# A change to a kernel

A Trainium2 kernel in raw Bass. Each change is traced through the code before it is run; then its result is given, and at the end why.

## The kernel

This version passes the check below. Parts that the changes do not touch are left out, as marked.

~~~python
import concourse.bass as bass
from concourse import mybir
from collections import namedtuple
from contextlib import ExitStack
F32 = mybir.dt.float32
BF16 = mybir.dt.bfloat16
U32 = mybir.dt.uint32
ALU = mybir.AluOpType
ACT = mybir.ActivationFunctionType
AX = mybir.AxisListType
BATCH, SEQ, D = 4, 256, 128
CTX_D = 64
# ... lines 13 to 15 left out
TILES = BATCH * SEQ // P
# ... lines 17 to 30 left out
W128 = ["cls_q", "cls_k", "cls_v", "cls_o", "loc_q", "loc_k", "loc_v", "loc_o",
        "self_q", "self_k", "self_v", "cross_q", "self_o", "lnz", "dt", "wy", "yact", "enc_q", "enc_o"]
W64 = ["cross_k", "cross_v", "enc_k", "enc_v"]
COLS = ["loc_q", "loc_k", "self_q", "self_k", "cross_q", "cross_k", "enc_q", "enc_k", "cls_q", "cls_k",
        "lnz", "dt", "wy", "yact", "h0", "g_sio", "g_ffn", "fc0", "fc1", "fc2", "fc3",
# ... lines 36 to 59 left out
class Job:
    def __init__(self, kind, b, name, qT, kvT, rows, w, cols, vrow, out=None, first=None):
        self.kind, self.b, self.name = kind, b, name
        self.qT, self.kvT, self.rows = qT, kvT, rows
        self.w, self.cols, self.vrow = w, cols, vrow
# ... lines 65 to 69 left out
def memory(nc, ctx):
# ... lines 71 to 80 left out
    m.bank = [ctx.enter_context(nc.psum_tensor(f"bank{i}", [P, 512], F32)) for i in range(8)]
    m.w128 = sb("w128", [P, len(W128), D])
# ... lines 83 to 85 left out
    m.cols = sb("cols", [P, len(COLS)])
# ... lines 87 to 131 left out
def col(m, name):
    return m.cols[:, COLS.index(name):COLS.index(name) + 1]
# ... lines 134 to 137 left out
def w128(m, name):
    return m.w128[:, W128.index(name), :]
# ... lines 140 to 149 left out
def chain(engine, sem, count=None):
# ... lines 151 to 156 left out
class ClassToken:
    def __init__(self, nc, m, dram, ctx):
# ... lines 159 to 169 left out
        self.uses = [(slot, "cls", i) for i, slot in enumerate(S_CLS[2:])]
# ... lines 171 to 182 left out
    def sync(self, sp, slot):
        m, dram = self.m, self.dram
        if slot == 0:
            sp.dma_start(m.xT[0][:, :], dram["xT"]).then_inc(self.in_x, 16)
            sp.dma_start(m.w128[:, :, :], dram["w128"]).then_inc(self.in_w, 16)
            sp.dma_start(m.cols[:, HEAD_COLS:], dram["cols"][:, HEAD_COLS:]).then_inc(self.in_c, 16)
            by_head = dram["cols"].rearrange("(d g h) c -> g d h c", d=HD, g=2)
            for g in range(2):
                sp.dma_start(m.cols[P // 2 * g:P // 2 * (g + 1), 0:HEAD_COLS], by_head[g, :, :, 0:HEAD_COLS]).then_inc(self.in_c, 16)
# ... lines 192 to 259 left out
    def tensor(self, pe, slot):
        m, t, B = self.m, self.nc.tensor, self.m.bank
# ... lines 262 to 265 left out
        if slot == S_CLS[0]:
            t.matmul(B[3][:, 0:BATCH], w128(m, "cls_q"), m.xT[0][:, 0:TOK:SEQ], start=True, stop=True).then_inc(self.s_q, 1)
            for c in range(2):
                t.matmul(B[c][:, :], w128(m, "cls_k"), m.xT[0][:, 512 * c:512 * c + 512],
                         start=True, stop=True).then_inc(self.s_k, 1)
            for i in range(TILES):
                t.matmul(B[2 + 3 * (i // 4)][:, (i % 4) * D:(i % 4 + 1) * D], m.xT[0][:, i * P:(i + 1) * P],
                         w128(m, "cls_v"), start=True, stop=True).then_inc(self.s_v, 1)
# ... lines 274 to 296 left out
        if slot == S_CLS[4]:
            pe.wait_ge(self.m1_read, self.m1_no["cls", 2])
            pe.wait_ge(self.s_cxe, 1)
            for b in range(BATCH):
                ins = t.matmul(B[7][0:1, b * D:(b + 1) * D], self.cc[:, b:b + 1], w128(m, "cls_o"), start=True, stop=True)
            ins.then_inc(self.m1_full, 1)
    def scalar(self, act, slot):
        m, s, B = self.m, self.nc.scalar, self.m.bank
        link = chain(act, self.achain, self.act_count)
        if slot == 0:
            act.wait_ge(self.in_c, 48)
            link(s.mul(m.qs_cols[:, :], m.cols[:, :], SCALE))
# ... lines 309 to 321 left out
    def vector(self, dve, slot):
        m, v, B = self.m, self.nc.vector, self.m.bank
        link = chain(dve, m.dve_done, m.dve_count)
        if slot == 0:
# ... lines 326 to 328 left out
            for name in H128[0:2]:
                v.tensor_copy(half_dim_head(h128(m, name)), dim_half_head(w128(m, name))).then_inc(self.halves, 1)
        if slot == S_CLS[0] + 1:
            for name in H128[2:]:
                v.tensor_copy(half_dim_head(h128(m, name)), dim_half_head(w128(m, name))).then_inc(self.halves, 1)
# ... lines 334 to 384 left out
F_GATED = 8
# ... lines 386 to 415 left out
def keep_warm(nc, m, bank, times):
    for _ in range(times):
        nc.tensor.matmul(bank[:, :], m.identb[:, :], m.causal_qk[:, 0:4, :], start=True, stop=True)
# ... lines 419 to 432 left out
def attention_pipeline(nc, m, jobs, tag, max_banks, side=None, then=None, cleared=False, fill=16, dve_first=False, tight=False):
# ... lines 434 to 443 left out
    B = m.bank
# ... lines 445 to 449 left out
    out_no = {n: i for i, n in enumerate(outs)}
    masked = {FULL: [], CAUSAL: [(h, "pool") for h in range(HEADS)],
              LOCAL: [(h, ("pe", "pool", "pe", "dve")[h % 4]) for h in range(HEADS)]}
    def kept_by(engine, n, heads=HEADS):
# ... lines 454 to 456 left out
    scaled = [n for n in outs if jobs[n].out["xT"] is None]
# ... lines 458 to 463 left out
    m0_no = {(s, n): i for i, (_, s, n) in enumerate(m0)}
    m1_no = {(s, n): i for i, (_, s, n) in enumerate(m1)}
    with ctx:
# ... lines 467 to 503 left out
        def inside(slot, offset):
            for n, first in enumerate(start):
# ... lines 506 to 524 left out
        def _(sp):
            for slot in range(slots):
# ... lines 527 to 531 left out
                for step, (offset, _) in enumerate(S_STACK):
# ... lines 533 to 540 left out
        def _(pool):
# ... lines 542 to 593 left out
            for slot in range(slots):
# ... lines 595 to 601 left out
                for step, offset in enumerate(S_PARTS):
# ... lines 603 to 606 left out
                if n is not None and jobs[n].out:
                    i = out_no[n]
                    w = 2 * QT if n in scaled else QT
                    pool.wait_ge(var_ready, i + 1)
                    if n in scaled:
                        scaled_variance(nc, m.veps[:, QT:2 * QT], m.mv[:, 0:QT, 1], MOE_EPS).then_inc(veps_ready, 1)
                    g.tensor_scalar(m.veps[:, 0:QT], m.mv[:, 0:QT, 1], LN_EPS, None, ALU.add).then_inc(veps_ready, 1)
                    pool.wait_ge(veps_ready, i + 1 + sum(k <= n for k in scaled))
# ... lines 615 to 620 left out
        def _(pe):
            t = nc.tensor
            for slot in range(slots):
# ... lines 624 to 672 left out
                if n is not None:
                    pe.wait_ge(m0_read, m0_no["ott", n])
                    if steps[n] is not LAST:
                        keep_warm(nc, m, M0, F_OTT)
# ... lines 677 to 683 left out
                if n is not None and jobs[n].out:
                    pe.wait_ge(m0_read, m0_no["yt", n])
                    if steps[n] is not LAST:
                        keep_warm(nc, m, M0, F_YT)
# ... lines 688 to 695 left out
                if nm is not None:
# ... lines 697 to 700 left out
                    if r == 0:
                        if nm == 0:
                            pe.wait_ge(high_in, 1)
                        keep_warm(nc, m, MX[c % NMX], fill if nm == 0 else F_STACK)
                        pe.wait_ge(stack[nm % 4], 16 * TERMS * (nm // 4 + 1))
                    elif slot < S_HEAD:
                        keep_warm(nc, m, PV[0], F_FILL)
# ... lines 708 to 710 left out
                if nh is not None:
                    score_bank_free(pe, nh, h)
                    if h == 0:
                        keep_warm(nc, m, score_bank(nh, h), F_SHIFT)
# ... lines 715 to 775 left out
        def _(act):
            s = nc.scalar
            for slot in range(slots):
# ... lines 779 to 781 left out
                if n is not None:
# ... lines 783 to 786 left out
                    s.activation(m.qk32[n % 2][:, 0:SEQ], M0[:, 0:SEQ], ACT.Identity, bias=j.cols[0], scale=SCALE)
                    s.activation(m.qk32[n % 2][:, SEQ:2 * SEQ], M0[:, SEQ:2 * SEQ], ACT.Identity,
                                 bias=j.cols[1]).then_inc(m0_read, 1)
# ... lines 790 to 836 left out
        def _(dve):
# ... lines 838 to 856 left out
            for slot in range(slots):
# ... lines 858 to 917 left out
                if n is not None and jobs[n].out:
# ... lines 919 to 921 left out
                    if n in scaled:
# ... lines 923 to 952 left out
def layer0_attention(nc, m, dram):
    with ExitStack() as ctx:
# ... lines 955 to 958 left out
        for b in range(BATCH):
            j = Job(LOCAL, b, "local", m.xT[0], m.xT[0], P, (h128(m, "loc_q"), h128(m, "loc_k"), w128(m, "loc_v")),
                    (scol(m, "loc_q"), col(m, "loc_k")), row(m, "loc_v"),
                    out=dict(w=w128(m, "loc_o"), bias="loc_o", x=m.x[0], y=m.x[1], xT=m.xT[1], cls=True, wait=None))
            j.out_of = None
            jobs.append(j)
        for b in range(BATCH):
            j = Job(CAUSAL, b, "self", m.xT[1], m.xT[1], P, (h128(m, "self_q"), h128(m, "self_k"), w128(m, "self_v")),
# ... lines 967 to 969 left out
            j = Job(FULL, b, "cross", m.xT[1], m.ctxT, CTX_D, (h128(m, "cross_q"), h64(m, "cross_k"), w64(m, "cross_v")),
                    (scol(m, "cross_q"), col(m, "cross_k")), row(m, "cross_v"), first=True,
                    out=dict(w=w128(m, "self_o"), bias="self_o", x=m.x[1], y=m.x[2], xT=None, cls=False, wait=b + 1))
# ... lines 973 to 976 left out
def layer1_cross(nc, m, router, last_norm, top2):
    jobs = []
    for b in range(BATCH):
        j = Job(FULL, b, "enc", m.xT[1], m.ctxT, CTX_D, (h128(m, "enc_q"), h64(m, "enc_k"), w64(m, "enc_v")),
                (scol(m, "enc_q"), col(m, "enc_k")), row(m, "enc_v"),
                out=dict(w=w128(m, "enc_o"), bias="enc_o", x=m.x[1], y=m.x[2], xT=m.xT[0], cls=False, wait=None))
# ... lines 983 to 986 left out
def expert_choice(nc, m, dram, ctx, rec):
    part = Core()
    sem = lambda n: m.ctx.enter_context(nc.semaphore("moe_" + n))
    sb = lambda n, s, d=F32: ctx.enter_context(nc.sbuf_tensor("moe_" + n, s, d))
    B = m.bank
# ... lines 992 to 999 left out
    xnT = m.xT[0]
# ... lines 1001 to 1020 left out
    gate = sb("gate", [P, TILES, E0])
# ... lines 1022 to 1053 left out
    part.uses = ([(S_NORM_COL, "norm_col", 0)] + [(slot, "xs", k) for k, (slot, _, _) in enumerate(S_TURN)]
                 + [(slot, "routed", k) for k, (slot, _) in enumerate(S_ROUTED)])
# ... lines 1056 to 1143 left out
    def routed(bank, sequences, done):
        for b in sequences:
            ins = nc.tensor.matmul(bank[QUARTER * b:QUARTER * (b + 1), 0:SEQ], wr[:, :], xnT[:, b * SEQ:(b + 1) * SEQ], start=True, stop=True)
        ins.then_inc(done, 1)
    def tensor(pe, slot):
# ... lines 1149 to 1152 left out
        if slot in S_WARM:
            keep_warm(nc, m, B[0], S_WARM[slot])
        for k, (at, lo, hi) in enumerate(S_TURN):
# ... lines 1156 to 1159 left out
        for k, (at, sequences) in enumerate(S_ROUTED):
# ... lines 1161 to 1164 left out
    def tensor_on(pe):
        t = nc.tensor
        keep_warm(nc, m, B[0], F_LAST)
# ... lines 1168 to 1175 left out
        keep_warm(nc, m, B[7], F_ROUTE)
# ... lines 1177 to 1193 left out
        keep_warm(nc, m, B[7], F_EXPERT)
# ... lines 1195 to 1221 left out
        for r in range(PAIRS):
            if r >= 2:
                pe.wait_ge(h_in, r - 1)
            for half in range(2):
                keep_warm(nc, m, B[7], F_EXPERT)
# ... lines 1227 to 1244 left out
    def weighed_by_norm(bank, lo, hi):
        return nc.scalar.activation(xnT[:, lo * P:hi * P], bank[:, 0:(hi - lo) * P], ACT.Copy, scale=norm_col[:, :])
# ... lines 1247 to 1249 left out
    def scalar(act, slot):
# ... lines 1251 to 1255 left out
        for k, (at, lo, hi) in enumerate(S_TURN):
# ... lines 1257 to 1259 left out
        for k, (at, sequences) in enumerate(S_ROUTED):
# ... lines 1261 to 1264 left out
    def scalar_on(act):
# ... lines 1266 to 1271 left out
        s.activation(gate[:, :, :], lgT[:, :, :], ACT.Exp).then_inc(ex_in, 1)
# ... lines 1273 to 1287 left out
    def vector(dve, slot):
# ... lines 1289 to 1297 left out
        for i, at in enumerate(S_MERGE):
            if slot == at:
                draw(link, three, pooled[:, 0:CAP], three, i)
    def vector_on(dve):
# ... lines 1302 to 1315 left out
        for k, op in enumerate((ALU.is_gt, ALU.is_equal)):
# ... lines 1317 to 1354 left out
        def softmax():
            dve.wait_ge(ex_in, 1)
            link(v.tensor_reduce(red[:, :], gate[:, :, :], AX.X, ALU.add))
            link(v.reciprocal(inv[:, :], red[:, :]))
            link(v.tensor_tensor(gate[:, :, :], gate[:, :, :], inv[:, :].unsqueeze(2).broadcast_to([P, TILES, E0]), ALU.mult))
            link(v.tensor_scalar(pick[:, :, :], posT[:, :, :], 1.0, None, ALU.is_ge))
            link(v.tensor_tensor(gate[:, :, :], gate[:, :, :], pick[:, :, :], ALU.mult))
        def assigned():
            link(v.tensor_reduce(red[:, :], gate[:, :, :], AX.X, ALU.add))
# ... lines 1364 to 1366 left out
            link(v.tensor_tensor(gate[:, :, :], gate[:, :, :], inv[:, :].unsqueeze(2).broadcast_to([P, TILES, E0]), ALU.mult))
        def gate_terms():
            link(v.tensor_copy(gl[:, :, 0, :], gate[:, :, :]))
            link(v.tensor_tensor(grem[:, :, :], gate[:, :, :], gl[:, :, 0, :], ALU.subtract))
# ... lines 1371 to 1419 left out
                ins = v.bn_aggr(m.mv[:, i, :], m.stats[:, i, :])
            ins.then_inc(var_ready, 1)
        def norm_out(k):
            dve.wait_ge(var_ready, k + 1)
            dve.wait_ge(rms_ready, k + 1)
            for i in (2 * k, 2 * k + 1):
                ins = v.tensor_scalar(m.x[1][:, i, :], out_rows(i), m.mv[:, i, 0:1], m.rms[:, i:i + 1], ALU.subtract, ALU.mult)
            if k % 2:
                ins.then_inc(rec.xn_ready, 1)
        spread_of(0)
        spread_of(1)
        norm_out(0)
        spread_of(2)
        norm_out(1)
        spread_of(3)
        norm_out(2)
        norm_out(3)
        rec.vector_on(dve)
    part.sync, part.gpsimd, part.tensor, part.scalar, part.vector = sync, gpsimd, tensor, scalar, vector
    part.sync_on, part.gpsimd_on, part.tensor_on, part.scalar_on, part.vector_on = sync_on, gpsimd_on, tensor_on, scalar_on, vector_on
    return part
def recurrence(nc, m, dram, ctx):
    part = Core()
    sem = lambda n: m.ctx.enter_context(nc.semaphore("rec_" + n))
    sb = lambda n, s, d=F32: ctx.enter_context(nc.sbuf_tensor("rec_" + n, s, d))
    B = m.bank
    a = m.arena
    x3, xr = m.x[0], m.x[2]
    xnT, xn = m.xT[0], m.x[1]
    zg, fg, og, sg, h, yT = [a[:, 8192 + 1024 * i:9216 + 1024 * i] for i in range(6)]
    hid = [a[:, 14336:16384].rearrange("p (f t) -> p f t", f=FT), a[:, 12288:14336].rearrange("p (f t) -> p f t", f=FT)]
    sq = [m.qk32[i][:, :].rearrange("p (t d) -> p t d", d=D) for i in range(2)]
    sil = [m.hid[:, i, :] for i in range(2)]
    ndt = sb("ndt", [P, 1])
    table = sb("table", [P, 1])
    ms_ready, rs_ready, xn_ready, tr_mm, tr_in = [sem(n) for n in ("ms_ready", "rs_ready", "xn_ready", "tr_mm", "tr_in")]
    p_mm, p_in, sg_in, neg, h_ready, y_mm, y_in, yt_mm = [sem(n) for n in (
        "p_mm", "p_in", "sg_in", "neg", "h_ready", "y_mm", "y_in", "yt_mm")]
    ffn_mm, s_in, hid_in, out_mm, var_ready, rstd_ready, zf = [sem(n) for n in (
        "ffn_mm", "s_in", "hid_in", "out_mm", "var_ready", "rstd_ready", "zf")]
    xt_mm, xt_in, rest, ones_in = sem("xt_mm"), sem("xt_in"), sem("rest"), sem("ones_in")
    scaled_in, factors, zeroed = sem("scaled_in"), sem("factors"), sem("zeroed")
    part.xn_ready, part.hid = xn_ready, hid
    def tiles(c):
        return slice(4 * c, 4 * c + 4)
    def cols(c):
        return slice(512 * c, 512 * c + 512)
    def sync_on(sp):
        sp.dma_start(m.fcw[:, 0:4608], dram["last"]).then_inc(m.last_loaded, 16)
    def gpsimd_on(pool):
        g = nc.gpsimd
        def power(c, done, count):
            g.tensor_tensor(m.rstd[:, tiles(c)], m.veps[:, tiles(c)], m.eps[:, 0:1].broadcast_to([P, 4]), ALU.pow).then_inc(done, 1)
            pool.wait_ge(done, count)
        def rows_back():
            link = chain(pool, factors)
            link(g.tensor_scalar(m.rstd[:, :], m.mv[:, :, 1], LN_EPS, None, ALU.add))
            link(g.tensor_tensor(m.rstd[:, :], m.rstd[:, :], m.eps[:, 0:1].broadcast_to([P, TILES]), ALU.pow))
            link(g.tensor_tensor(m.rstd[:, :], m.rstd[:, :], m.veps[:, :], ALU.mult))
            link(g.tensor_tensor(m.rstd[:, :], m.rstd[:, :], m.rms[:, :], ALU.mult))
            for c in range(2):
                pool.wait_ge(xn_ready, c + 1)
                g.tensor_tensor(x3[:, tiles(c), :], xn[:, tiles(c), :], m.rstd[:, tiles(c)].unsqueeze(2).broadcast_to([P, 4, D]),
                                ALU.mult).then_inc(scaled_in, 1)
            pool.wait_ge(scaled_in, 2)
        rows_back()
        stack_rest(nc, m, rest, 0)
        g.memset(m.arena[:, 16384:20480], 0.0).then_inc(zeroed, 1)
        pool.wait_ge(zeroed, 1)
        for c in range(2):
            pool.wait_ge(ms_ready, c + 1)
            power(c, rs_ready, c + 1)
        stack_rest(nc, m, rest, 1)
        pool.wait_ge(rest, 2)
        pool.wait_ge(var_ready, 1)
        power(0, rstd_ready, 1)
    def tensor_on(pe):
        t = nc.tensor
        def transposed(c, count):
            pe.wait_ge(xn_ready, count)
# ... lines 1500 to 1509 stand in the diff
        def gated_back(c):
            pe.wait_ge(y_in, c + 1)
            for i in range(4):
                ins = t.transpose(B[c][:, i * P:(i + 1) * P], yT[:, 512 * c + i * P:512 * c + (i + 1) * P], m.ident[:, :])
            ins.then_inc(yt_mm, 1)
        def unit(u):
            c, f = divmod(u, FT)
            if u >= 3:
                pe.wait_ge(hid_in, u - 2)
            k = 2 + 2 * (u % 3)
            t.matmul(B[k][:, :], m.w_fc[:, f * P:(f + 1) * P], xnT[:, cols(c)], start=True, stop=True)
            t.matmul(B[k + 1][:, :], m.w_act[:, f * P:(f + 1) * P], xnT[:, cols(c)], start=True, stop=True).then_inc(ffn_mm, 1)
        def product_first():
            pe.wait_ge(hid_in, FT)
            for i in range(4):
                for f in range(FT):
# ... lines 1526 to 1542 stand in the diff
        transposed(1, 4)
        unit(2)
        unit(3)
        pe.wait_ge(tr_in, 4)
        unit(4)
        product_first()
        unit(5)
        unit(6)
        unit(7)
        pe.wait_ge(zf, 1)
        for i in range(4):
            ins = t.transpose(B[0][:, i * P:(i + 1) * P], m.x[1][:, i, :], m.ident[:, :])
        ins.then_inc(xt_mm, 1)
    def scalar_on(act):
        s = nc.scalar
        def turned(c, g, count):
            act.wait_ge(tr_mm, count)
            s.activation(xnT[:, cols(c)], B[c][:, :], ACT.Copy, scale=col(m, g)).then_inc(tr_in, 1)
        def silu(u):
            act.wait_ge(ffn_mm, u + 1)
            if u >= 2:
                act.wait_ge(hid_in, u - 1)
            s.activation(sil[u % 2], B[3 + 2 * (u % 3)][:, :], ACT.Silu, bias=col(m, f"act{u % FT}")).then_inc(s_in, 1)
        s.mul(ndt[:, :], col(m, "dt"), -1.0).then_inc(neg, 1)
        act.wait_ge(neg, 1)
# ... lines 1568 to 1574 stand in the diff
            act.wait_ge(p_mm, 3 * c + 2)
            s.activation(zg[:, cols(c)], B[3 + 3 * c][:, :], ACT.Sigmoid, bias=col(m, "lnz")).then_inc(p_in, 1)
            act.wait_ge(p_mm, 3 * c + 3)
            s.activation(sg[:, cols(c)], B[4 + 3 * c][:, :], ACT.Sigmoid, bias=col(m, "yact")).then_inc(sg_in, 1)
        act.wait_ge(neg, 2)
        s.activation(table[:, :], ndt[:, :], ACT.Silu).then_inc(neg, 1)
        turned(0, "g_ffn", 3)
        silu(0)
        silu(1)
        turned(1, "g_ffn", 4)
        for u in range(2, 2 * FT):
            silu(u)
        act.wait_ge(xt_mm, 1)
        s.copy(m.xT[1][:, cols(0)], B[0][:, :]).then_inc(xt_in, 1)
    def vector_on(dve):
        v = nc.vector
        link = chain(dve, m.dve_done, m.dve_count)
        def by_tile(t):
            return t.rearrange("p (t d) -> p t d", d=D)
        def squares(x, c):
            link(v.tensor_tensor(sq[c], x[:, tiles(c), :], x[:, tiles(c), :], ALU.mult))
            link(v.tensor_reduce(m.veps[:, tiles(c)], sq[c], AX.X, ALU.add))
            v.tensor_scalar(m.veps[:, tiles(c)], m.veps[:, tiles(c)], 1.0 / D, RMS_EPS, ALU.mult, ALU.add).then_inc(ms_ready, 1)
        def scaled(x, c, count):
# ... lines 1599 to 1607 stand in the diff
        def gate(c):
            dve.wait_ge(sg_in, c + 1)
            link(v.scalar_tensor_tensor(out=sg[:, cols(c)], in0=B[4 + 3 * c][:, :], scalar=col(m, "yact"), in1=sg[:, cols(c)],
                                        op0=ALU.add, op1=ALU.mult))
        def gated(c):
            dve.wait_ge(y_mm, c + 1)
            v.scalar_tensor_tensor(out=yT[:, cols(c)], in0=B[c][:, :], scalar=col(m, "wy"), in1=sg[:, cols(c)],
                                   op0=ALU.add, op1=ALU.mult).then_inc(y_in, 1)
        def added(c):
            dve.wait_ge(yt_mm, c + 1)
            dve.wait_ge(scaled_in, c + 1)
            link(v.tensor_tensor(xr[:, tiles(c), :], by_tile(B[c][:, :]), x3[:, tiles(c), :], ALU.add))
        def residual(c):
            link(v.tensor_tensor(xr[:, tiles(c), :], xr[:, tiles(c), :], x3[:, tiles(c), :], ALU.add))
            link(v.tensor_tensor(xr[:, tiles(c), :], xr[:, tiles(c), :],
                                 row(m, "mlp_out").unsqueeze(1).broadcast_to([P, 4, D]), ALU.add))
        def hidden(u):
            c, f = divmod(u, FT)
            dve.wait_ge(s_in, u + 1)
            v.scalar_tensor_tensor(out=hid[c][:, f, :], in0=B[2 + 2 * (u % 3)][:, :],
                                   scalar=col(m, f"fc{f}"), in1=sil[u % 2], op0=ALU.add, op1=ALU.mult).then_inc(hid_in, 1)
        def spread_first():
            dve.wait_ge(out_mm, 1)
            link(v.tensor_tensor(xr[:, tiles(0), :], xr[:, tiles(0), :], by_tile(B[0][:, :]), ALU.add))
            for i in range(4):
                link(v.bn_stats(m.stats[:, i, :], xr[:, i, :]))
            for i in range(4):
                ins = v.bn_aggr(m.mv[:, i, :], m.stats[:, i, :])
            link(ins)
            v.tensor_scalar(m.veps[:, tiles(0)], m.mv[:, tiles(0), 1], LN_EPS, None, ALU.add).then_inc(var_ready, 1)
        def norm_first():
            dve.wait_ge(rstd_ready, 1)
# ... lines 1640 to 1655 stand in the diff
        hidden(0)
        residual(1)
        for u in range(1, FT + 1):
            hidden(u)
        spread_first()
        hidden(FT + 1)
        norm_first()
        for u in range(FT + 2, 2 * FT):
            hidden(u)
    part.sync_on, part.gpsimd_on, part.tensor_on, part.scalar_on, part.vector_on = sync_on, gpsimd_on, tensor_on, scalar_on, vector_on
    return part
class LastNorm:
    def __init__(self, nc, m, hid):
        self.nc, self.m, self.hid = nc, m, hid
        self.table = m.sb("late_table", [P, 1])
        sem = lambda n: m.ctx.enter_context(nc.semaphore("late_" + n))
        self.uses = [(S_NORMED, "normed", 0)]
        self.var_ready, self.rstd_ready, self.z_ready, self.out_mm, self.exp_in = [sem(n) for n in (
            "var_ready", "rstd_ready", "z_ready", "out_mm", "exp_in")]
    def sync(self, sp, slot):
        pass
    def gpsimd(self, pool, slot):
        m = self.m
        if slot == S_POWER:
            pool.wait_ge(self.var_ready, 1)
            self.nc.gpsimd.tensor_tensor(m.rstd[:, 4:TILES], m.veps[:, 4:TILES], m.eps[:, 0:1].broadcast_to([P, 4]),
                                                                                      ALU.pow).then_inc(self.rstd_ready, 1)
            pool.wait_ge(self.rstd_ready, 1)
            shift = m.rms[:, 4:TILES]
            self.nc.gpsimd.tensor_tensor(shift, m.mv[:, 4:TILES, 0], m.rstd[:, 4:TILES], ALU.mult).then_inc(self.rstd_ready, 1)
            pool.wait_ge(self.rstd_ready, 2)
            self.nc.gpsimd.tensor_scalar(shift, shift, -1.0, None, ALU.mult).then_inc(self.rstd_ready, 1)
            pool.wait_ge(self.rstd_ready, 3)
        if slot == S_NEEDED:
            pool.wait_ge(self.z_ready, 1)
    def tensor(self, pe, slot):
        m = self.m
        if slot == S_PRODUCT:
            for i in range(4):
                for f in range(FT):
                    ins = self.nc.tensor.matmul(m.bank[1][:, i * D:(i + 1) * D], self.hid[:, f, i * P:(i + 1) * P],
                                                m.w_out[:, f, :], start=(f == 0), stop=(f == FT - 1))
            ins.then_inc(self.out_mm, 1)
        if slot == S_MAX:
            pe.wait_ge(self.var_ready, 1)
        if slot == S_NORMED:
            pe.wait_ge(self.m1_read, self.m1_no["normed", 0])
            pe.wait_ge(self.z_ready, 1)
            for i in range(4):
                ins = self.nc.tensor.transpose(m.bank[7][:, i * P:(i + 1) * P], m.x[1][:, 4 + i, :], m.ident[:, :])
            ins.then_inc(self.m1_full, 1)
        if slot == S_NEEDED:
            pe.wait_ge(self.m1_read, self.m1_no["normed", 0] + 1)
    def scalar(self, act, slot):
        m = self.m
        if slot == S_SUMMED:
            self.nc.scalar.activation(self.table[:, :], m.eps[:, 0:1], ACT.Exp).then_inc(self.exp_in, 1)
        if slot == S_NORM:
            act.wait_ge(self.rstd_ready, 3)
            for i in range(4, TILES):
                ins = self.nc.scalar.activation(m.x[1][:, i, :], m.x[2][:, i, :], ACT.Identity, bias=m.rms[:, i:i + 1],
                                                scale=m.rstd[:, i:i + 1])
            ins.then_inc(self.z_ready, 1)
        if slot == S_NORMED + 1:
            act.wait_ge(self.m1_full, self.m1_no["normed", 0] + 1)
            self.nc.scalar.copy(m.xT[1][:, 512:TOK], m.bank[7][:, :]).then_inc(self.m1_read, 1)
    def vector(self, dve, slot):
        m, v = self.m, self.nc.vector
        link = chain(dve, m.dve_done, m.dve_count)
        xr, second = m.x[2], slice(4, TILES)
        if slot == S_SUMMED:
            dve.wait_ge(self.out_mm, 1)
            link(v.tensor_tensor(xr[:, second, :], xr[:, second, :], m.bank[1][:, :].rearrange("p (t d) -> p t d", d=D), ALU.add))
            for i in range(4, TILES):
                link(v.bn_stats(m.stats[:, i, :], xr[:, i, :]))
            for i in range(4, TILES):
                ins = v.bn_aggr(m.mv[:, i, :], m.stats[:, i, :])
            link(ins)
            v.tensor_scalar(m.veps[:, second], m.mv[:, second, 1], LN_EPS, None, ALU.add).then_inc(self.var_ready, 1)
class Router:
    def __init__(self, nc, m, out, ctx):
        self.nc, self.m, self.out = nc, m, out
        sem = lambda n: m.ctx.enter_context(nc.semaphore("top_" + n))
        sb = lambda n, s, d=F32: ctx.enter_context(nc.sbuf_tensor("top_" + n, s, d))
        self.uses = [(slot, "lg", n) for n, slot in enumerate(S_LOGITS)] + [(S_COMB, "comb", 0)]
# ... lines 1741 to 1783 left out
    def combination(self, dve, link, c):
        v, ts = self.nc.vector, slice(4 * c, 4 * c + 4)
        dve.wait_ge(self.iot, 2)
        for k, t in enumerate((self.comb, self.comb2)):
# ... lines 1788 to 1840 left out
    def vector(self, dve, slot):
        m, v = self.m, self.nc.vector
        link = chain(dve, m.dve_done, m.dve_count)
        for n, first in enumerate(S_LOGITS):
# ... lines 1845 to 1859 left out
class Top2:
    def __init__(self, nc, m, out, router):
        self.nc, self.m, self.out, self.router = nc, m, out, router
        sem = lambda n: m.ctx.enter_context(nc.semaphore("top_" + n))
        B, a = m.bank, m.arena
# ... lines 1865 to 1875 left out
        m, t, B = self.m, self.nc.tensor, self.m.bank
# ... lines 1877 to 1912 left out
    def gated(self, dve, u):
        v = self.nc.vector
        c, f = divmod(u, HT)
        dve.wait_ge(self.s_in, u + 1)
        v.tensor_tensor(self.sil[u % 2], self.m.bank[2 * (u % 2) + 1][:, :], self.sil[u % 2], ALU.mult).then_inc(self.gs_in, 1)
        dve.wait_ge(self.gs_in, u + 1)
        if f % 3 == 0:
            dve.wait_ge(self.router.spread[c][f // 3], 64)
        if u >= 2:
            dve.wait_ge(self.o_mm, u - 1)
        v.tensor_tensor(self.hid[u % 2], self.router.weighing[c][:, f, :], self.sil[u % 2], ALU.mult).then_inc(self.hid_in, 1)
# ... lines 1924 to 1936 left out
    def vector(self, dve, slot):
        if slot - 2 in S_UNITS:
            self.gated(dve, S_UNITS.index(slot - 2))
    def sync_on(self, sp):
# ... lines 1941 to 1943 left out
        for k, (lo, hi) in enumerate(self.parts):
# ... lines 1945 to 1947 left out
    def gpsimd_on(self, pool):
        m, g = self.m, self.nc.gpsimd
        for k, (lo, hi) in enumerate(self.parts):
# ... lines 1951 to 1969 left out
    def vector_on(self, dve):
# ... lines 1971 to 1991 left out
        for u in range(len(S_UNITS) - 1, 2 * HT):
            self.gated(dve, u)
# ... lines 1994 to 2011 left out
def kernel(**inputs):
# ... lines 2013 to 2022 left out
    mats = {"cls_q": cw[0].T, "cls_k": cw[1].T, "cls_v": cw[2].T, "cls_o": a["L0_attn_out_w_cls"].T,
# ... lines 2024 to 2026 left out
            "lnz": a["L1_attn_w_ln_z"].T, "dt": a["L1_attn_w_dt"].T, "wy": a["L1_attn_w_y"].T, "yact": a["L1_attn_w_yact"].T,
# ... lines 2028 to 2030 left out
    cols = {"loc_q": heads_last(lb[0]), "loc_k": heads_last(lb[1]), "self_q": heads_last(a["L0_xattn_bq"]),
            "self_k": heads_last(a["L0_xattn_bk"]), "cross_q": heads_last(a["L0_xattn_bcq"]),
            "cross_k": heads_last(a["L0_xattn_bck"]), "enc_q": heads_last(a["L1_xattn_bq"]), "enc_k": heads_last(a["L1_xattn_bk"]),
            "cls_q": cb[0], "cls_k": cb[1], "lnz": a["L1_attn_b_ln_z"], "dt": a["L1_attn_b_dt"], "wy": a["L1_attn_b_y"],
            "yact": a["L1_attn_b_yact"], "h0": a["L1_attn_h0"], "g_sio": a["L1_attn_g_sio"], "g_ffn": a["L1_attn_g_ffn"]}
    for i in range(FT):
        cols[f"fc{i}"] = a["L1_attn_b_fc"][i * P:(i + 1) * P]
        cols[f"act{i}"] = a["L1_attn_b_fcact"][i * P:(i + 1) * P]
# ... lines 2039 to 2044 left out
    arrays = {
# ... lines 2046 to 2048 left out
        "w128": np.stack([mats[n] for n in W128], axis=1),
        "w64": np.stack([mats64[n] for n in W64], axis=1),
        "cols": np.stack([cols[n] for n in COLS], axis=1),
# ... lines 2052 to 2071 left out
~~~

## The check

Each version is built for the chip and then run in the instruction-level simulator with its race detector on. The run must end, and the outputs must be finite and agree with the reference within bounds. A version can fail by a data race, a semaphore race, a deadlock, NaN or inf, wrong values, a read of memory that it has not written, or a refusal by the build. The simulator fills memory that was never written with NaN and refuses most reads of bytes that still belong to an earlier tile.

## Change 1, to the kernel above

~~~diff
--- before.py
+++ after.py
@@ -1500,10 +1500,8 @@
             for i in range(4):
                 ins = t.transpose(B[c][:, i * P:(i + 1) * P], xn[:, 4 * c + i, :], m.ident[:, :])
             ins.then_inc(tr_mm, 1)
-        def projections(c):
-            pe.wait_ge(tr_in, c + 1)
-            for k, name in enumerate(("dt", "lnz", "yact")):
-                t.matmul(B[2 + 3 * c + k][:, :], w128(m, name), xnT[:, cols(c)], start=True, stop=True).then_inc(p_mm, 1)
+        def projection(c, k):
+            t.matmul(B[2 + 3 * c + k][:, :], w128(m, ("dt", "lnz", "yact")[k]), xnT[:, cols(c)], start=True, stop=True).then_inc(p_mm, 1)
         def mixed(c):
             pe.wait_ge(h_ready, 2 * c + 2)
             t.matmul(B[c][:, :], w128(m, "wy"), h[:, cols(c)], start=True, stop=True).then_inc(y_mm, 1)
@@ -1526,17 +1524,22 @@
                     ins = t.matmul(B[0][:, i * D:(i + 1) * D], hid[0][:, f, i * P:(i + 1) * P],
                                    m.w_out[:, f, :], start=(f == 0), stop=(f == FT - 1))
             ins.then_inc(out_mm, 1)
-        for c in range(2):
-            transposed(c, c + 1)
-        for c in range(2):
-            projections(c)
-        for c in range(2):
-            mixed(c)
-        for c in range(2):
-            gated_back(c)
-        keep_warm(nc, m, B[7], F_GATED)
+        transposed(0, 1)
+        pe.wait_ge(tr_in, 1)
+        for k in range(3):
+            projection(0, k)
+        transposed(1, 2)
+        pe.wait_ge(tr_in, 2)
+        projection(1, 0)
+        projection(1, 1)
+        mixed(0)
+        projection(1, 2)
+        gated_back(0)
+        mixed(1)
+        keep_warm(nc, m, B[2], F_GATED)
         pe.wait_ge(m.mlp_loaded, 48)
         transposed(0, 3)
+        gated_back(1)
         pe.wait_ge(tr_in, 3)
         unit(0)
         unit(1)
@@ -1568,7 +1571,6 @@
         s.activation(table[:, :], ndt[:, :], ACT.Sigmoid).then_inc(neg, 1)
         for c in range(2):
             turned(c, "g_sio", c + 1)
-        for c in range(2):
             act.wait_ge(p_mm, 3 * c + 1)
             s.activation(og[:, cols(c)], B[2 + 3 * c][:, :], ACT.Sigmoid, bias=ndt[:, :], scale=-1.0)
             s.activation(fg[:, cols(c)], B[2 + 3 * c][:, :], ACT.Sigmoid, bias=col(m, "dt"))
@@ -1599,9 +1601,10 @@
             dve.wait_ge(rs_ready, count)
             v.tensor_tensor(xn[:, tiles(c), :], x[:, tiles(c), :], m.rstd[:, tiles(c)].unsqueeze(2).broadcast_to([P, 4, D]),
                             ALU.mult).then_inc(xn_ready, 1)
-        def scans(c):
+        def added_gates(c):
             dve.wait_ge(p_in, c + 1)
             link(v.tensor_tensor(fg[:, cols(c)], fg[:, cols(c)], zg[:, cols(c)], ALU.mult))
+        def scans(c):
             for b in range(2 * c, 2 * c + 2):
                 sl = slice(b * SEQ, (b + 1) * SEQ)
                 v.tensor_tensor_scan(h[:, sl], og[:, sl], fg[:, sl], col(m, "h0"), ALU.mult, ALU.add).then_inc(h_ready, 1)
@@ -1640,16 +1643,20 @@
             for i in range(4):
                 link(v.tensor_scalar(m.x[1][:, i, :], xr[:, i, :], m.mv[:, i, 0:1], m.rstd[:, i:i + 1], ALU.subtract, ALU.mult))
             v.sem_inc(zf, 1)
-        for c in range(2):
-            scans(c)
-            gate(c)
-        for c in range(2):
-            gated(c)
-        for c in range(2):
-            added(c)
-            squares(xr, c)
-        for c in range(2):
-            scaled(xr, c, c + 1)
+        added_gates(0)
+        scans(0)
+        gate(0)
+        gated(0)
+        added_gates(1)
+        added(0)
+        squares(xr, 0)
+        scans(1)
+        scaled(xr, 0, 1)
+        gate(1)
+        gated(1)
+        added(1)
+        squares(xr, 1)
+        scaled(xr, 1, 2)
         residual(0)
         dve.wait_ge(zeroed, 1)
         value_ones(nc, m, ones_in)
~~~

### Trace

1. Hunks in order.
   - PE `projections(c)` becomes `projection(c, k)`, which loses its `tr_in` wait (banks 2+3c+k, `p_mm`).
   - The PE main order is rewritten: B[0], B[1], B[2..7]; semaphores `tr_mm`, `tr_in`, `p_mm`, `h_ready`, `y_mm`, `y_in`, `yt_mm`, `xn_ready`. The `keep_warm` bank moves from B[7] to B[2].
   - ACT: the two loops fuse, so `turned(1)` follows the four activations of c=0.
   - DVE: the `fg*zg` product moves from `scans` into `added_gates`.
   - DVE main order: the two halves are staggered.

2. The new PE list with its semaphore values.
   - `transposed(0,1)`: `xn_ready`≥1, B[0], `tr_mm`=1. Then `tr_in`≥1, and projections to B[2], B[3], B[4] take `p_mm` to 3.
   - `transposed(1,2)`: `xn_ready`≥2, B[1], `tr_mm`=2. Then `tr_in`≥2, and B[5], B[6] take `p_mm` to 5.
   - `mixed(0)`: `h_ready`≥2, B[0], `y_mm`=1. Then B[7], `p_mm`=6.
   - `gated_back(0)`: `y_in`≥1, B[0], `yt_mm`=1. `mixed(1)`: `h_ready`≥4, B[1], `y_mm`=2.
   - Warm matmuls in B[2], `transposed(0,3)` into B[0], `gated_back(1)` into B[1], `yt_mm`=2, then `tr_in`≥3 and `unit(0)`.
   - `p_mm` still runs in the order dt, lnz, yact for c=0 and then c=1, which matches ACT's 3c+1, 3c+2, 3c+3. Every lost `tr_in` wait reappears in the main list.

3. Can the engines wait in a ring?
   - ACT c=0 needs `tr_mm` 1 and `p_mm` 1 to 3, all issued before PE needs anything from DVE's recurrence. `turned(1)` needs `tr_mm` 2, whose `xn_ready` 2 comes from `norm_out(3)`, ahead of `rec.vector_on`.
   - DVE: `p_in` 1, scans to `h_ready` 2, `sg_in` 1, then `y_mm` 1. PE reaches `mixed(0)` after `tr_in` 2, which needs only ACT.
   - `added_gates(1)` needs `p_in` 2, so `p_mm` 5, which PE issues before `mixed(0)`. `added(0)` needs `yt_mm` 1, and `gated(0)` has already raised `y_in` to 1.
   - `scans(1)` gives `h_ready` 4. `scaled(xr, 0, 1)` needs `rs_ready` 1; Pool needs `ms_ready` 1 from `squares(xr, 0)`, already issued.
   - `gate(1)` needs `sg_in` 2 from `p_mm` 6. `gated(1)` needs `y_mm` 2, and PE has passed `gated_back(0)`.
   - PE's `transposed(0,3)` needs `xn_ready` 3, raised before `gate(1)`. `added(1)` needs `yt_mm` 2 from `gated_back(1)`. `squares(xr, 1)` then feeds Pool's second trip. No ring is found.

4. Are B[0] and B[1] free at each rewrite?
   - B[0]: ACT's read ends with `tr_in` 1, waited before `mixed(0)`. DVE `gated(0)` reads it and raises `y_in` 1, which `gated_back(0)` waits on. `added(0)` reads it under `link` before `scaled` raises `xn_ready` 3, which `transposed(0,3)` waits on.
   - B[1]: `tr_in` 2 precedes `mixed(1)`; `y_in` 2 precedes `gated_back(1)`; `transposed(1, 4)` waits `xn_ready` 4, after `added(1)`. Both banks close.

5. Does the warm filling in B[2] meet a reader? ACT's `og` and `fg` reads of B[2] precede the `zg` activation that raises `p_in` 1; the Trainium skill states ACT is strict FIFO. DVE waits on `p_in` 1 before the scans, and PE waited on `h_ready` 4. B[2] is therefore idle, and `unit(0)` overwrites it on the same queue with `start=True`. The old bank, B[7], would now have `gate(1)` reading it with no PE wait between; the bank change avoids that. The operand width is 4×128=512 columns, one bank.

6. Later banks. `unit(0)` takes B[2], B[3]; `unit(1)` B[4], B[5]; `unit(2)` B[6], B[7]. PE has waited on `y_in` 2, which follows `gate(0)` and `gate(1)` on DVE, and those follow `sg_in` 1 and 2 on ACT. All six banks have been read.

7. SBUF on the new DVE order.
   - `xn` tiles 0 are rewritten by `scaled(xr, 0, 1)`. Pool's read of them raises `scaled_in`, and `rs_ready` 1 comes after Pool waits on `scaled_in` 2. PE's transpose is older than `yt_mm` 1.
   - `m.veps` tiles 0 are written by `squares(xr, 0)`. Pool's whole-tile read is in a linked step before `scaled_in` 1, on which `added(0)` waits.
   - `m.rstd`: Pool writes tiles 4..7 while DVE reads 0..3, which are disjoint. `sq[0]` and `sq[1]` are separate buffers.
   - `fg` half 1 is multiplied under `link` before `scans(1)`. `h` and `yT` halves are columns 0..511 and 512..1023. `hid[1]` overlies `h` and `yT`, but its first write comes at `hidden(4)`, after `unit(4)`, later than `gated_back(1)`.
   - `xnT` half 0 is rewritten after `tr_mm` 3, past its projections in PE order. `residual(0)` rewrites `xr` only after `scaled` has read it, with `link` waits on DVE between them.

8. Another wait really becomes weaker. Formerly `transposed(1, 2)`, with `xn_ready`≥2, stood before the projections to B[2], B[3], B[4]. Now they follow `xn_ready` 1 only, while DVE may still run `spread_of(3)`, `norm_out(2)` and `norm_out(3)`, which read `out_rows(i)` for tiles 4 to 7. Does `out_rows` lie in B[2..4]? Its definition is left out. Two packed banks, B[0] and B[1], would be safe, as the kept waits for those banks suit; a bank per pair within 2 to 4 would race. The printed lines show no such placement, so this stays open rather than found.

9. ACT's fusion leaves `og`, `fg`, `zg`, `sg` with the same columns and counts. The `table` reload still waits on `neg` 2. Each semaphore keeps its single incrementing engine, so counts cannot be met by a different source. No new operand kind appears.

10. Weighing: order, banks and buffers close on the printed waits. The riskiest new access is projection(0, k) into B[2..4] under `xn_ready` 1 alone, which no printed line contradicts. The riskiest one that can be checked, the warm matmuls in B[2], is closed by `pe.wait_ge(h_ready, 2 * c + 2)` in `mixed(1)`. The forecast is a pass, with a bank race against the late `norm_out` reads as the main doubt.

Verdict before the run: it passes the check (chance of passing: 66 in 100).

### Result

The version passed the check. It also gave the right result on a Trainium2 chip.

## Why change 1 passed

A near version failed with a data race:

~~~text
PsumBankConflict: PSUM bank conflict (core 0): PE WRITE(bank7) and the earlier Activation READ(bank7) both use PSUM bank 7, partitions 0-31, and nothing orders them: the earlier instruction is Activation instruction #303 and engine PE is only synchronized with Activation instructions through #302.
Prior Instruction I-4735 : ACT Activation wait:S[rec_p_mm]>=6 out=[dt.float32@arena_set+11776:[[20480, 128], [1, 512]]] in=[dt.float32@bank7_set:[[512, 128], [1, 512]], dt.float32@cols_set+13:[[25, 128], [1, 1]], 1, 0] func=ActivationFunctionType.Sigmoid  update:S[rec_sg_in]++1
[cut]
~~~

From that version to this one:

~~~diff
--- before.py
+++ after.py
@@ -1537,5 +1537,5 @@
         gated_back(0)
         mixed(1)
-        keep_warm(nc, m, B[7], F_GATED)
+        keep_warm(nc, m, B[2], F_GATED)
         pe.wait_ge(m.mlp_loaded, 48)
         transposed(0, 3)
~~~

The riskiest place is the filler after `mixed(1)`. In the earlier order, both `gated_back` calls came before it, so PE had waited on `y_in` 2. That follows `gate(1)` and its `dve.wait_ge(sg_in, c + 1)`. In the new order, `gated_back(1)` comes after the filler, so the strongest PE wait there is `h_ready` 4 in `mixed(1)`.

`h_ready` 4 follows `added_gates(1)`, which needs `p_in` 2. It therefore covers ACT only through the second `zg` activation. The next ACT instruction, the second `sg` activation, reads B[7] and raises `sg_in` to 2.

The near version put the filler in B[7]. Its message names that read, with `p_mm` ≥ 6 and output to the `sg` half, as instruction #303, with PE synchronized only through #302. This matches the count above.

`keep_warm(nc, m, B[2], F_GATED)` is the line that keeps it right. The last readers of B[2] are the first `og` and `fg` activations, which come before `p_in` 1 and so before `h_ready` 4. `unit(0)` writes B[2] later on the same queue.

The deciding rule, that two engines may not use the same bank and partition quadrant unless something orders them, comes from the message and from the Trainium skill's PSUM page.

The trace in hindsight. The forecast was right. Step 5 decided it: it places the B[2] readers before `h_ready` 4 and sees that B[7] would lose its protection. For B[7] it names only DVE's `gate(1)`, which is indeed unordered too; the message reports the earlier ACT read. Recounting found no false conclusion. In step 7, an overlap on `m.rstd` does not arise in the new order: Pool writes tiles 4..7 only after `ms_ready` 2, which DVE raises in `squares(xr, 1)`, after `scaled(xr, 0, 1)` has read tiles 0..3.

Step 8 rested on the left-out definition of `out_rows`. The pass settles that doubt for the simulator: no bank conflict between the first projections and the late `norm_out` reads was reported. The width of 512 columns in step 5 also assumes a last axis of 128 that is not printed. The right result on the chip is one reported outcome; by itself it does not prove the absence of a race.

To carry over. When a reordering moves filler matmuls ahead of a wait, recount which instruction of each PSUM reader the remaining waits cover. Check the filler's bank against the next reader instruction beyond that point.
